# A change to a kernel

A Trainium2 kernel in raw Bass. Each change is traced through the code before it is run; then its result is given, and at the end why.

## The inputs

From the reference program:

~~~python
kernel_name = 'mk_cond_seq_d1_seqx_r8_09b598'
~~~

The reference program's inputs, by name, type and shape:

~~~text
x: float32 [128, 32, 128]
itok_B_6_14: int32 [128]
L0_cond_ln_g: float32 [128]
L0_cond_ln_b: float32 [128]
L0_cond_subj_emb: float32 [32, 64]
L0_cond_hyp_w1: float32 [64, 128]
L0_cond_hyp_b1: float32 [128]
L0_cond_hyp_w2: float32 [128, 128]
L0_cond_hyp_b2: float32 [128]
L0_cond_sty_w1: float32 [128, 64]
L0_cond_sty_b1: float32 [64]
L0_cond_sty_w2: float32 [64, 256]
L0_cond_sty_b2: float32 [256]
L0_cond_router_w: float32 [128, 8]
L0_cond_exp_w1: float32 [8, 128, 512]
L0_cond_exp_b1: float32 [8, 512]
L0_cond_exp_w2: float32 [8, 512, 128]
L0_cond_exp_b2: float32 [8, 128]
~~~

## The kernel

This version passes the check below. Parts that the changes do not touch are left out, as marked.

~~~python
import concourse.bass as bass
from concourse import mybir
from contextlib import ExitStack
B, T, D = 128, 32, 128
E, FF = 8, 512
SE, SH, S2 = 64, 128, 64
P = 128
FC = FF // P
TOPK = 2
GROUP_T = (12, 20)
GROUPS = len(GROUP_T)
T0 = (0, 12, 32)
LOAD_T = 8
CHUNK = 4
NCH = T // CHUNK
ROW = D + 2
MIN_TILES = [TOPK * n * B // P for n in GROUP_T]
TILES = [m + E - 1 for m in MIN_TILES]
NT = sum(TILES)
REGION = [n * B + P for n in GROUP_T]
GROUP_ROWS = [E * r + (E - 1) * P for r in REGION]
GROUP_AT = [0, GROUP_ROWS[0]]
TABLE_ROWS = sum(GROUP_ROWS)
AHEAD = 10
SPREAD = TILES[0] - 6
MEAN_PE, VAR_PE = 5, 5
NOWHERE = 1 << 20
RING = 8
EPS_LN, EPS_IN, EPS_SP = 1e-5, 1e-8, 1e-8
BIG = 1e30
def later(i, n):
    return i >= n if isinstance(i, int) else True
def is_tile(i):
    return 0 <= i < NT if isinstance(i, int) else True
def each_tile(eng, n_tiles, step):
    for k in range(RING):
        step(0, k)
    with eng.Fori(1, NT // RING, 1) as turn:
        for k in range(RING):
            step(turn, k)
    for i in range(NT // RING * RING, n_tiles):
        step(i // RING, i % RING)
def conditional_moe_kernel(nc, x, ids, ln_g, ln_b, subj_emb, hyp_w1, hyp_b1, hyp_w2, hyp_b2,
                           sty_w1, sty_b1, sty_w2, sty_b2, router_w, exp_w1, exp_b1, exp_w2, exp_b2, out):
    fp32, f32r, i32 = mybir.dt.float32, mybir.dt.float32r, mybir.dt.int32
    ALU, ACT, AX = mybir.AluOpType, mybir.ActivationFunctionType, mybir.AxisListType
    ctx = ExitStack()
    with ctx:
        def sb(name, shape, dt=fp32):
            return ctx.enter_context(nc.sbuf_tensor(name, shape, dt))
        def sem(name):
            return ctx.enter_context(nc.semaphore(name))
        rows = nc.dram_tensor("rows", [TABLE_ROWS, ROW], fp32, kind="Internal").ap()
        results = nc.dram_tensor("results", [TOPK * B * T, D], fp32, kind="Internal").ap()
        X = sb("X", [P, T, D])
        Z = sb("Z", [P, T, D])
        Q = sb("Q", [P, T, D])
        H = sb("H", [P, T, ROW])
        raw2 = Z[:, :, :].rearrange("p t d -> p (t d)")
        W1h, W1l = sb("W1h", [P, E * FF], f32r), sb("W1l", [P, E * FF], f32r)
        W2 = sb("W2", [P, E * FC, 2, D], f32r)
        B1 = sb("B1", [P, E * FF])
        raw1 = B1[:, :]
        B2 = sb("B2", [P, E * D], f32r)
        pick2 = sb("pick2", [P, P], f32r)
        pickf = sb("pickf", [P, P])
        ident = sb("ident", [P, P])
        lower = sb("lower", [P, P])
        ones = sb("ones", [P, max(GROUP_T) * E])
# ... lines 70 to 91 left out
        mk = sb("mk", [P, TOPK, T * E])
        rt = sb("rt", [P, 6, T * E])
        rs = sb("rs", [P, 12, T])
        gate = sb("gate", [P, TOPK, T])
# ... lines 96 to 107 left out
        at_i = sb("at_i", [1, max(TILES)], i32)
        tn = sb("tn", [1, 4, max(TILES)])
        row_of = sb("row_of", [1, NT], i32)
        expert_of = sb("expert_of", [1, NT], i32)
        expert2_of = sb("expert2_of", [1, NT], i32)
        fill_at = sb("fill_at", [1, GROUPS * E], i32)
        tile_in = sb("tile_in", [P, RING, ROW])
        hTh, hTl = sb("hTh", [P, 2, P], f32r), sb("hTl", [P, 2, P], f32r)
        hid = sb("hid", [P, 2, FF])
        b2raw = hid[:, :, :].rearrange("p n f -> p (n f)")[:, 0:E * D]
        gTh, gTl = sb("gTh", [P, 2, FF], f32r), sb("gTl", [P, 2, FF], f32r)
        y = sb("y", [P, 4, D])
        ps = ctx.enter_context(nc.psum_tensor("ps", [P, 8, 512], fp32))
        pSeT, pHyp1, pHyp2, pSty1 = ps[0:SE, 0, 0:P], ps[0:SH, 0, P:2 * P], ps[0:SH, 0, 2 * P:3 * P], ps[0:S2, 0, 3 * P:4 * P]
        pSty = ps[:, 1, 0:2 * D]
        pMean, pVar = ps[:, 2, :], ps[:, 3, :]
        pLogit = ps[:, 1, 2 * D:2 * D + T * E]
        pCount = ps[:, 0, 0:2 * GROUPS * E]
        pHT = [ps[:, 4 + n, :] for n in range(4)]
        pHid, pGT = [ps[:, n, :] for n in range(2)], [ps[:, 2 + n, :] for n in range(2)]
        pTile, pY = [ps[:, 4 + n, 0:P] for n in range(2)], [ps[:, 6 + n, 0:2 * D] for n in range(2)]
        x_in = [sem(f"x_in{c}") for c in range(T // LOAD_T)]
        ids_in, se_in, style_in, norm_in = sem("ids_in"), sem("se_in"), sem("style_in"), sem("norm_in")
        w1_in, w2_in, b1_in, b2_in = sem("w1_in"), sem("w2_in"), sem("b1_in"), sem("b2_in")
        ident_ready, consts, b2_zero = sem("ident_ready"), sem("consts"), sem("b2_zero")
# ... lines 133 to 140 left out
        h_ready, hT_ps, hT_sb, logit_ps = sem("h_ready"), sem("hT_ps"), sem("hT_sb"), sem("logit_ps")
        d_ready, exp_ready, runs_ready, count_ps = sem("d_ready"), sem("exp_ready"), sem("runs_ready"), sem("count_ps")
        second_ready = sem("second_ready")
        place_ready, gate_ready, fill_ready, tiles_ready = (
            sem(n) for n in ("place_ready", "gate_ready", "fill_ready", "tiles_ready"))
        w1_hi, w1_lo, w2_hi, w2_lo, b2_hi, b2_lo = (
            sem(n) for n in ("w1_hi", "w1_lo", "w2_hi", "w2_lo", "b2_hi", "b2_lo"))
        sent = [[sem(f"sent{c}_{k}") for k in range(TOPK)] for c in range(NCH)]
        filled = [sem(f"filled{g}") for g in range(GROUPS)]
        loaded = [sem(f"loaded{n}") for n in range(RING)]
        returned = [sem(f"returned{n}") for n in range(4)]
        to_return = sem("to_return")
        tile_ps, tile_hi, tile_lo = sem("tile_ps"), sem("tile_hi"), sem("tile_lo")
        hid_ps, hid_sb, g_ps, g_hi, g_lo, y_ps, y_half, y_sb = (
            sem(n) for n in ("hid_ps", "hid_sb", "g_ps", "g_hi", "g_lo", "y_ps", "y_half", "y_sb"))
        back_in = [[sem(f"back{c}_{k}") for k in range(TOPK)] for c in range(NCH)]
        sum_ready, out_early, out_ready, out_done = (
            sem(n) for n in ("sum_ready", "out_early", "out_ready", "out_done"))
        block = ctx.enter_context(nc.Block())
        def times_returned(turn, k):
            return 16 * (2 * turn + k // 4 + 1)
        chunks_of = [range(T0[g] // CHUNK, T0[g + 1] // CHUNK) for g in range(GROUPS)]
        res = results.rearrange("(k b t) d -> k b t d", k=TOPK, b=B)
        @block.sync
        def _(sp):
            for c in range(T // LOAD_T):
                t = slice(c * LOAD_T, (c + 1) * LOAD_T)
                sp.dma_start(X[:, t, :], x[:, t, :]).then_inc(x_in[c], 16)
            sp.wait_ge(style_in, 16 * 8)
            sp.wait_ge(se_in, 16)
            sp.dma_start(raw1.rearrange("d (e f) -> d e f", e=E), exp_w1.rearrange("e d f -> d e f")).then_inc(w1_in, 16)
            sp.wait_ge(b2_zero, 1)
            for r in (64, 96):
                sp.dma_start(b2raw[r:r + 1, :], exp_b2.rearrange("(a e) d -> a (e d)", a=1)).then_inc(b2_in, 16)
            def fill(g):
                sp.wait_ge(fill_ready, g + 1)
                for n in range(E - 1):
                    r = GROUP_AT[g] + E * REGION[g] + n * P
                    sp.dma_start(rows[r:r + P, :], filling[:, :]).then_inc(filled[g], 16)
                for e in range(E):
                    j = g * E + e
                    r = sp.value_load(fill_at[0:1, j:j + 1], min_val=0, max_val=TABLE_ROWS - P)
                    sp.dma_start(rows[bass.ds(r, P), :], filling[:, :]).then_inc(filled[g], 16)
            sp.wait_ge(consts, 1)
            fill(0)
            sp.wait_ge(h_ready, NCH)
            sp.dma_start(raw2.rearrange("p (n d) -> p n d", d=D),
                         exp_w2.rearrange("e (c p) d -> p (e c) d", p=P)).then_inc(w2_in, 16)
            fill(1)
            def load(turn, k):
                i = turn * RING + k
                r = sp.value_load(row_of[0:1, bass.ds(i, 1)], min_val=0, max_val=TABLE_ROWS - P)
                if later(turn, 1):
                    sp.wait_ge(returned[k % 4], times_returned(turn - 1, k))
                sp.dma_start(tile_in[:, k, :], rows[bass.ds(r, P), :]).then_inc(loaded[k], 16)
            def loads(first, last):
                lo, hi = max(-(-first // RING), 1), last // RING
                for i in range(first, min(lo * RING, last)):
                    load(i // RING, i % RING)
                if hi > lo:
                    with sp.Fori(lo, hi, 1) as turn:
                        for k in range(RING):
                            load(turn, k)
                for i in range(max(hi, lo) * RING, last):
                    load(i // RING, i % RING)
            def group_written(g):
                for c in chunks_of[g]:
                    for k in range(TOPK):
                        sp.wait_ge(sent[c][k], 16 * CHUNK)
                sp.wait_ge(filled[g], 16 * (2 * E - 1))
            def results_back(g):
                for c in chunks_of[g]:
                    t = slice(c * CHUNK, (c + 1) * CHUNK)
                    sp.dma_start(Z[:, t, :], res[0][:, t, :]).then_inc(back_in[c][0], 16)
                    sp.dma_start(Q[:, t, :], res[1][:, t, :]).then_inc(back_in[c][1], 16)
            def put_out(c):
                t = slice(c * CHUNK, (c + 1) * CHUNK)
                sp.dma_start(out[:, t, :], X[:, t, :]).then_inc(out_done, 16)
            sp.wait_ge(tiles_ready, 1)
            group_written(0)
            loads(0, TILES[0])
            sp.wait_ge(tiles_ready, 2)
            group_written(1)
            early = NT // RING * RING - 2 * RING
            loads(TILES[0], early)
            for n in range(4):
                sp.wait_ge(returned[n], 16 * len(range(n, TILES[0], 4)))
            sp.wait_ge(w2_lo, 1)
            results_back(0)
            loads(early, NT)
            for n, c in enumerate(chunks_of[0]):
                sp.wait_ge(out_early, n + 1)
                put_out(c)
            for n in range(4):
                sp.wait_ge(returned[n], 16 * len(range(n, NT, 4)))
            results_back(1)
            for n, c in enumerate(chunks_of[1]):
# ... lines 238 to 241 left out
        def _(pool):
            steps = [0]
            def settle(ins):
                steps[0] += 1
                ins.then_inc(pool_step, 1)
                pool.wait_ge(pool_step, steps[0])
# ... lines 248 to 252 left out
            pool.indirect_dma_start(out=se[:, :], out_offset=None, in_=subj_emb[:, :],
                                    in_offset=bass.IndirectOffsetOnAxis(ap=idx[:, 0:1], axis=0)).then_inc(se_in, 16)
            pool.memset(lower[:, :], 1.0)
            pool.memset(scan[:, :], 0.0)
            pool.memset(pickf[:, :], 0.0)
            pool.memset(b2raw, 0.0).then_inc(b2_zero, 1)
            settle(pool.memset(filling[:, :], 0.0))
            for r in (64, 96):
                settle(pool.memset(pickf[r:r + 1, :], 1.0))
            pool.iota(filling[:, D + 1:D + 2].bitcast(i32), [[0, 1]], base=NOWHERE, channel_multiplier=0)
            pool.affine_select(out=lower[:, :], in_=lower[:, :], compare_op=ALU.is_gt, fill=0.0,
                               base=0, pattern=[[1, P]], channel_multiplier=-1)
# ... lines 265 to 267 left out
            settle(pool.iota(tie_i[:, :], [[-1, E]], base=E, channel_multiplier=0))
            pool.tensor_copy(at[:, :], at_i[:, :])
            pool.tensor_copy(first[:, :], first_i[:, :])
            pool.tensor_copy(pick2[:, :], pickf[:, :])
            pool.tensor_copy(tie[:, :], tie_i[:, :]).then_inc(consts, 1)
            settle(pool.iota(H[:, :, D + 1:D + 2].bitcast(i32), [[1, T], [0, 1]], base=0, channel_multiplier=T))
            def send(t, k):
                pool.indirect_dma_start(out=rows[:, :], out_offset=bass.IndirectOffsetOnAxis(ap=place[:, k, t:t + 1], axis=0),
                                        in_=H[:, t, :], in_offset=None).then_inc(sent[t // CHUNK][k], 16)
            def turn_over(c):
                pool.wait_ge(sent[c][0], 16 * CHUNK)
                t = slice(c * CHUNK, (c + 1) * CHUNK)
                pool.iota(H[:, t, D + 1:D + 2].bitcast(i32), [[1, CHUNK], [0, 1]], base=B * T + c * CHUNK, channel_multiplier=T)
                settle(pool.tensor_copy(H[:, t, D:D + 1], gate[:, 1, t].rearrange("p (t a) -> p t a", a=1)))
# ... lines 282 to 293 left out
            def give_back(turn, k):
                i = turn * RING + k
                pool.wait_ge(y_sb, i + 1)
                if not isinstance(i, int):
                    pool.sem_inc(to_return, 1)
                pool.indirect_dma_start(out=results[:, :],
                                        out_offset=bass.IndirectOffsetOnAxis(ap=tile_in[:, k, D + 1:D + 2].bitcast(i32), axis=0),
                                        in_=y[:, k % 4, :], in_offset=None,
                                        bounds_check=limit, oob_is_err=False).then_inc(returned[k % 4], 16)
# ... lines 303 to 312 left out
            with pool.Fori(-(-TILES[0] // RING), NT // RING - 1, 1) as turn:
                for k in range(RING):
                    give_back(turn, k)
            for i in range(last_turns, NT):
                give_back(i // RING, i % RING)
                n, which = divmod(i - last_turns - 4, 2)
                if 0 <= n < len(chunks_of[0]):
# ... lines 320 to 328 left out
        def _(act):
# ... lines 330 to 341 left out
            def layer_sd(c):
                t = slice(c * LOAD_T, (c + 1) * LOAD_T)
                act.wait_ge(var_ready, c + 1)
                act.activation(st[:, 2, t], st[:, 1, t], ACT.Sqrt).then_inc(sd_ready, 1)
            def layer_norm(c):
                act.wait_ge(rsd_ready, c + 1)
                for t in range(c * LOAD_T + LOAD_T // 2, (c + 1) * LOAD_T):
                    last = act.activation(Z[:, t, :], X[:, t, :], ACT.Identity, scale=st[:, 3, t:t + 1], bias=st[:, 5, t:t + 1])
                last.then_inc(z_act, 1)
# ... lines 351 to 376 left out
            def turned_out(g):
                for n in chunks_of[g]:
                    act.wait_ge(hT_ps, n + 1)
                    act.activation(Q[:, 4 * n:4 * n + 4, :], pHT[n % 4].rearrange("p (t d) -> p t d", d=P), ACT.Copy).then_inc(hT_sb, 1)
            def exponentials(g):
                te = slice(T0[g] * E, T0[g + 1] * E)
                t = slice(T0[g], T0[g + 1])
                act.wait_ge(d_ready, g + 1)
                act.activation(rt[:, 1, te], rt[:, 0, te], ACT.Exp)
                act.wait_ge(second_ready, g + 1)
                act.activation(rs[:, 8, t], rs[:, 2, t], ACT.Exp).then_inc(exp_ready, 1)
            act.wait_ge(var_ps, 1)
            act.wait_ge(vt_ready, 1)
            turned_out(0)
            exponentials(0)
            act.wait_ge(b2_in, 16 * 2)
            act.activation(B2[:, :], b2raw, ACT.Copy).then_inc(b2_hi, 1)
            act.wait_ge(w1_in, 16)
            act.activation(W1h[:, :], raw1, ACT.Copy).then_inc(w1_hi, 1)
            turned_out(1)
            exponentials(1)
            act.wait_ge(w1_lo, 1)
            act.dma_start(B1[:, :], exp_b1.rearrange("(a e) f -> a (e f)", a=1).to_broadcast([P, E * FF])).then_inc(b1_in, 16)
            act.wait_ge(w2_in, 16)
            act.activation(W2[:, :, 0, :], raw2.rearrange("p (n d) -> p n d", d=D), ACT.Copy).then_inc(w2_hi, 1)
            def step(turn, k):
                i = turn * RING + k
                if is_tile(i):
                    act.wait_ge(tile_ps, i + 1)
                    if later(i, 2):
                        act.wait_ge(hid_ps, i - 1)
                    act.activation(hTh[:, k % 2, :], pTile[k % 2], ACT.Copy).then_inc(tile_hi, 1)
                if is_tile(i - 2):
                    act.wait_ge(g_ps, i - 1)
                    if later(i, 4):
                        act.wait_ge(y_ps, i - 3)
                    act.activation(gTh[:, k % 2, :], pGT[k % 2], ACT.Relu).then_inc(g_hi, 1)
                if is_tile(i - 3):
                    m = k - 3
                    act.wait_ge(y_ps, i - 2)
                    if later(i, 7):
                        act.wait_ge(returned[m % 4], 16 * (2 * turn + (m + 8) // 4 - 2))
                    act.activation(y[:, m % 4, :], pY[m % 2][:, 0:D], ACT.Copy, scale=tile_in[:, m % RING, D:D + 1]).then_inc(y_half, 1)
            each_tile(act, NT + 3, step)
        @block.vector
        def _(dve):
            steps = [0]
            def settle(ins):
                steps[0] += 1
                ins.then_inc(dve_step, 1)
                dve.wait_ge(dve_step, steps[0])
            def over_t(ap, n):
                return ap.rearrange("p (a d) -> p a d", a=1).to_broadcast([P, n, D])
            def over_e(ap, n):
                return ap.rearrange("p (t a) -> p t a", a=1).to_broadcast([P, n, E])
            V = nc.vector
            MEAN, VAR, SD, RSD, TMP, MRSD = range(6)
# ... lines 434 to 495 left out
            def make_h(n):
                t = slice(4 * n, 4 * n + 4)
                settle(V.tensor_tensor(H[:, t, 0:D], Z[:, t, :], over_t(co[:, A, :], 4), ALU.mult))
                V.tensor_tensor(H[:, t, 0:D], H[:, t, 0:D], over_t(co[:, C, :], 4), ALU.add).then_inc(h_ready, 1)
            D0, EX, S0, D1, GE, S1 = range(6)
            def route(g):
# ... lines 502 to 506 left out
                J = slice(g * E, (g + 1) * E)
# ... lines 508 to 534 left out
                dve.wait_ge(count_ps, g + 1)
                V.tensor_tensor(cnt[:, 2, J], cnt[:, 1, J], pCount[:, J], ALU.add)
                settle(V.reciprocal(rs[:, 9, ts], rs[:, 7, ts]))
                V.tensor_tensor(gate[:, 1, ts], rs[:, 6, ts], rs[:, 9, ts], ALU.mult)
                V.tensor_tensor(H[:, ts, D], rs[:, 5, ts], rs[:, 9, ts], ALU.mult).then_inc(gate_ready, 1)
                settle(V.tensor_tensor(both_g.rearrange("p (j t) -> p j t", t=n), scan_g.rearrange("p (j t) -> p j t", t=n),
                                       cnt[:, 2, J].rearrange("p (j a) -> p j a", a=1).to_broadcast([P, E, n]), ALU.add))
# ... lines 542 to 544 left out
                settle(V.tensor_reduce(rs[:, 11, ts], te(rt[:, S1, :]), AX.X, ALU.add))
                V.tensor_copy(place[:, 0, ts], rs[:, 10, ts]).then_inc(place_ready, 1)
                V.tensor_copy(place[:, 1, ts], rs[:, 11, ts]).then_inc(place_ready, 1)
            def list_tiles(g):
                J = slice(g * E, (g + 1) * E)
                total = pCount[0:1, GROUPS * E + g * E:GROUPS * E + (g + 1) * E]
                settle(V.scalar_tensor_tensor(tt[:, 5, J], first[0:1, J], 1.0, total, ALU.add, ALU.add))
                V.tensor_copy(fill_at[:, J], tt[:, 5, J]).then_inc(fill_ready, 1)
                settle(V.tensor_scalar(tt[:, 0, J], total, float(P - 1), None, ALU.add))
                settle(V.tensor_copy(tt_i[:, 0, J], tt[:, 0, J]))
                settle(V.tensor_scalar(tt_i[:, 1, J], tt_i[:, 0, J], P.bit_length() - 1, P.bit_length() - 1,
                                       ALU.logical_shift_right, ALU.logical_shift_left))
                settle(V.tensor_copy(tt[:, 2, J], tt_i[:, 1, J]))
                V.tensor_scalar(tt[:, 4, J], tt[:, 2, J], -1.0, float(REGION[g]), ALU.mult, ALU.add)
                settle(V.tensor_tensor_scan(tt[:, 3, J], ones[0:1, 0:E], tt[:, 2, J], 0.0, ALU.mult, ALU.add))
                z = slice(g * E + E - 1, g * E + E)
                settle(V.scalar_tensor_tensor(tt[:, 4, z], tt[:, 3, z], float(-P * MIN_TILES[g]), tt[:, 4, z], ALU.add, ALU.add))
                m = TILES[g]
                ie = lambda ap: ap[:, 0:m * E].rearrange("p (i e) -> p i e", e=E)
                per_tile = at[:, 0:m].rearrange("p (i a) -> p i a", a=1).to_broadcast([1, m, E])
                per_expert = lambda a: tt[:, a, J].rearrange("p (a e) -> p a e", a=1).to_broadcast([1, m, E])
                settle(V.tensor_tensor(ie(tw[:, 0, :]), per_tile, per_expert(3), ALU.is_ge))
                settle(V.tensor_tensor(ie(tw[:, 1, :]), ie(tw[:, 0, :]), per_expert(4), ALU.mult))
                V.tensor_reduce(tn[:, 0, 0:m], ie(tw[:, 0, :]), AX.X, ALU.add)
                settle(V.tensor_reduce(tn[:, 1, 0:m], ie(tw[:, 1, :]), AX.X, ALU.add))
                tiles = slice(sum(TILES[:g]), sum(TILES[:g + 1]))
                V.tensor_scalar(tn[:, 2, 0:m], tn[:, 0, 0:m], float(E - 1), float(FF), ALU.min, ALU.mult)
                settle(V.scalar_tensor_tensor(tn[:, 3, 0:m], tn[:, 1, 0:m], float(GROUP_AT[g]), at[:, 0:m], ALU.add, ALU.add))
                V.tensor_copy(expert_of[:, tiles], tn[:, 2, 0:m])
                V.tensor_scalar(expert2_of[:, tiles], tn[:, 2, 0:m], 2.0, None, ALU.mult)
                V.tensor_copy(row_of[:, tiles], tn[:, 3, 0:m]).then_inc(tiles_ready, 1)
                dve.wait_ge(tiles_ready, g + 1)
            dve.wait_ge(consts, 1)
            ahead = T0[1] // CHUNK + 2
# ... lines 579 to 581 left out
            for n in range(ahead, NCH):
                make_h(n)
            list_tiles(0)
            dve.wait_ge(w1_hi, 1)
            V.tensor_tensor(W1l[:, :], raw1, W1h[:, :].bitcast(fp32), ALU.subtract).then_inc(w1_lo, 1)
            route(1)
            list_tiles(1)
            dve.wait_ge(b2_hi, 1)
            V.tensor_tensor(B2[96:97, :], b2raw[96:97, :], B2[96:97, :].bitcast(fp32), ALU.subtract).then_inc(b2_lo, 1)
            dve.wait_ge(w2_hi, 1)
            V.tensor_tensor(W2[:, :, 1, :], raw2.rearrange("p (n d) -> p n d", d=D), W2[:, :, 0, :].bitcast(fp32), ALU.subtract).then_inc(w2_lo, 1)
            dve.wait_ge(b1_in, 16)
            def step(turn, k):
                i = turn * RING + k
                if is_tile(i):
                    dve.wait_ge(tile_hi, i + 1)
                    V.tensor_tensor(hTl[:, k % 2, :], pTile[k % 2], hTh[:, k % 2, :].bitcast(fp32), ALU.subtract).then_inc(tile_lo, 1)
                if is_tile(i - 1):
                    w = dve.value_load(expert_of[0:1, bass.ds(i - 1, 1)], min_val=0, max_val=(E - 1) * FF)
                    dve.wait_ge(hid_ps, i)
                    if later(i, 3):
                        dve.wait_ge(g_ps, i - 2)
                    V.tensor_tensor(hid[:, (k - 1) % 2, :], pHid[(k - 1) % 2], B1[:, bass.ds(w, FF)], ALU.add).then_inc(hid_sb, 1)
                if is_tile(i - 2):
                    dve.wait_ge(g_hi, i - 1)
                    V.scalar_tensor_tensor(gTl[:, k % 2, :], pGT[k % 2], 0.0, gTh[:, k % 2, :].bitcast(fp32), ALU.max, ALU.subtract).then_inc(g_lo, 1)
                if is_tile(i - 3):
                    m = k - 3
                    dve.wait_ge(y_half, i - 2)
                    V.scalar_tensor_tensor(y[:, m % 4, :], pY[m % 2][:, D:2 * D], tile_in[:, m % RING, D:D + 1], y[:, m % 4, :],
                                           ALU.mult, ALU.add).then_inc(y_sb, 1)
            each_tile(dve, NT + 3, step)
            for c in chunks_of[1]:
                t = slice(c * CHUNK, (c + 1) * CHUNK)
                dve.wait_ge(back_in[c][0], 16)
# ... lines 617 to 620 left out
        def _(pe):
# ... lines 622 to 628 left out
            def sum_z(n):
                pe.wait_ge(z_act if n % 2 else z_ready, n // 2 + 1)
                return mm(pMean, ident[:, :], Z[:, 4 * n:4 * n + 4, :].rearrange("p t d -> p (t d)"), start=(n == 0), stop=(n == MEAN_PE - 1))
# ... lines 632 to 640 left out
            mm(pSty, sty1T[:, :], w_sty2[:, :], start=True, stop=False)
            mm(pSty, ones[0:1, 0:P], b_sty2[:, :], start=False, stop=True).then_inc(sty_ps, 1)
            for n in range(VAR_PE):
                pe.wait_ge(sq_ready, n + 1)
                last = mm(pVar, ident[:, :], Q[:, 4 * n:4 * n + 4, :].rearrange("p t d -> p (t d)"), start=(n == 0), stop=(n == VAR_PE - 1))
            last.then_inc(var_ps, 1)
            def turn_h(n):
                pe.wait_ge(h_ready, n + 1)
                if n >= 4:
                    pe.wait_ge(hT_sb, n - 3)
                for a in range(4):
                    last = nc.tensor.transpose(pHT[n % 4][:, a * P:(a + 1) * P], H[:, 4 * n + a, 0:D], ident[:, :])
                last.then_inc(hT_ps, 1)
            def logits(n):
                pe.wait_ge(hT_sb, n + 1)
                for t in range(4 * n, 4 * n + 4):
                    last = mm(pLogit[:, t * E:(t + 1) * E], Q[:, t, :], w_router[:, :], start=True, stop=True)
                return last
            pe.wait_ge(consts, 1)
            def counts(g):
                pe.wait_ge(runs_ready, g + 1)
                mm(pCount[:, g * E:(g + 1) * E], lower[:, :], cnt[:, 0, g * E:(g + 1) * E], start=True, stop=True)
                mm(pCount[:, (GROUPS + g) * E:(GROUPS + g + 1) * E], ones[:, 0:P], cnt[:, 0, g * E:(g + 1) * E],
                   start=True, stop=True).then_inc(count_ps, 1)
            pe.wait_ge(norm_in, 16 * 3)
            for g in range(GROUPS):
# ... lines 667 to 669 left out
                        logits(n - 1)
                logits(chunks_of[g][-1]).then_inc(logit_ps, 1)
                counts(g)
            pe.wait_ge(tiles_ready, 2)
            pe.wait_ge(w1_hi, 1)
            pe.wait_ge(w1_lo, 1)
            pe.wait_ge(b2_lo, 1)
            def weights_of(i):
                return pe.value_load(expert2_of[0:1, bass.ds(i, 1)], min_val=0, max_val=(E - 1) * 2 * FF)
            def turn_rows(turn, k):
                i = turn * RING + k
                pe.wait_ge(loaded[k], 16 * (turn + 1))
                if later(i, 2):
                    pe.wait_ge(tile_lo, i - 1)
                nc.tensor.transpose(pTile[k % 2], tile_in[:, k, 0:D], ident[:, :]).then_inc(tile_ps, 1)
            def first_product(i, k, w2):
                w = w2 // 2
                pe.wait_ge(tile_hi, i + 1)
                if later(i, 2):
                    pe.wait_ge(hid_sb, i - 1)
                mm(pHid[k % 2], hTh[:, k % 2, :], W1h[:, bass.ds(w, FF)], start=True, stop=False)
                mm(pHid[k % 2], hTh[:, k % 2, :], W1l[:, bass.ds(w, FF)], start=False, stop=False)
                pe.wait_ge(tile_lo, i + 1)
                mm(pHid[k % 2], hTl[:, k % 2, :], W1h[:, bass.ds(w, FF)], start=False, stop=True).then_inc(hid_ps, 1)
            def turn_hidden(i, k):
                pe.wait_ge(hid_sb, i + 1)
                if later(i, 2):
                    pe.wait_ge(g_lo, i - 1)
                for c in range(FC):
                    last = nc.tensor.transpose(pGT[k % 2][:, c * P:(c + 1) * P], hid[:, k % 2, c * P:(c + 1) * P], ident[:, :])
                last.then_inc(g_ps, 1)
            W2_flat = W2[:, :, :, :].rearrange("p n h d -> p (n h d)")
            def second_product(i, k, w2):
                pe.wait_ge(g_hi, i + 1)
                if later(i, 2):
                    pe.wait_ge(y_sb, i - 1)
                for c in range(FC):
                    mm(pY[k % 2], gTh[:, k % 2, c * P:(c + 1) * P], W2_flat[:, bass.ds(w2 + c * 2 * D, 2 * D)], start=(c == 0), stop=False)
                mm(pY[k % 2][:, 0:D], pick2[:, :], B2[:, bass.ds(w2 // 8, D)], start=False, stop=False)
                pe.wait_ge(g_lo, i + 1)
                for c in range(FC):
                    last = mm(pY[k % 2][:, 0:D], gTl[:, k % 2, c * P:(c + 1) * P], W2_flat[:, bass.ds(w2 + c * 2 * D, D)], start=False, stop=(c == FC - 1))
                last.then_inc(y_ps, 1)
            held = {}
            def step(turn, k):
                i = turn * RING + k
                if k == 0:
                    held.clear()
                if is_tile(i):
                    turn_rows(turn, k)
                if is_tile(i - 1):
                    if k - 1 not in held:
                        held[k - 1] = weights_of(i - 1)
                    first_product(i - 1, k - 1, held[k - 1])
                if is_tile(i) and k < RING - 1:
                    held[k] = weights_of(i)
                if is_tile(i - 3) and k - 3 not in held:
                    held[k - 3] = weights_of(i - 3)
                if is_tile(i - 2):
                    turn_hidden(i - 2, k)
                if is_tile(i - 3):
                    if isinstance(i, int) and i == 3:
                        pe.wait_ge(w2_lo, 1)
                    second_product(i - 3, k - 3, held[k - 3])
            each_tile(pe, NT + 3, step)
_INS = ['x', 'itok_B_6_14', 'L0_cond_ln_g', 'L0_cond_ln_b', 'L0_cond_subj_emb', 'L0_cond_hyp_w1', 'L0_cond_hyp_b1',
        'L0_cond_hyp_w2', 'L0_cond_hyp_b2', 'L0_cond_sty_w1', 'L0_cond_sty_b1', 'L0_cond_sty_w2', 'L0_cond_sty_b2',
        'L0_cond_router_w', 'L0_cond_exp_w1', 'L0_cond_exp_b1', 'L0_cond_exp_w2', 'L0_cond_exp_b2']
def kernel(**inputs):
# ... lines 739 to 744 left out
    for name in _INS:
        a = _np.ascontiguousarray(inputs[name])
        arrays[f"in_{name}_dram"] = a
        args.append(nc.dram_tensor(f"in_{name}_dram", a.shape, _mybir.dt.from_np(a.dtype), kind="ExternalInput").ap())
    args.append(nc.dram_tensor("out_0_dram", (B, T, D), _mybir.dt.float32, kind="ExternalOutput").ap())
# ... lines 750 to 753 left out
~~~

## The check

Each version is built for the chip and then run in the instruction-level simulator with its race detector on. The run must end, and the outputs must be finite and agree with the reference within bounds. A version can fail by a data race, a semaphore race, a deadlock, NaN or inf, wrong values, a read of memory that it has not written, or a refusal by the build. The simulator fills memory that was never written with NaN and refuses most reads of bytes that still belong to an earlier tile.

## Change 1, to the kernel above

~~~diff
--- before.py
+++ after.py
@@ -7,9 +7,9 @@
 P = 128
 FC = FF // P
 TOPK = 2
-GROUP_T = (12, 20)
+GROUP_T = (16, 16)
 GROUPS = len(GROUP_T)
-T0 = (0, 12, 32)
+T0 = (0, 16, 32)
 LOAD_T = 8
 CHUNK = 4
 NCH = T // CHUNK
@@ -42,7 +42,7 @@
         step(i // RING, i % RING)
 def conditional_moe_kernel(nc, x, ids, ln_g, ln_b, subj_emb, hyp_w1, hyp_b1, hyp_w2, hyp_b2,
                            sty_w1, sty_b1, sty_w2, sty_b2, router_w, exp_w1, exp_b1, exp_w2, exp_b2, out):
-    fp32, f32r, i32 = mybir.dt.float32, mybir.dt.float32r, mybir.dt.int32
+    fp32, i32 = mybir.dt.float32, mybir.dt.int32
     ALU, ACT, AX = mybir.AluOpType, mybir.ActivationFunctionType, mybir.AxisListType
     ctx = ExitStack()
     with ctx:
@@ -56,14 +56,13 @@
         Z = sb("Z", [P, T, D])
         Q = sb("Q", [P, T, D])
         H = sb("H", [P, T, ROW])
-        raw2 = Z[:, :, :].rearrange("p t d -> p (t d)")
-        W1h, W1l = sb("W1h", [P, E * FF], f32r), sb("W1l", [P, E * FF], f32r)
-        W2 = sb("W2", [P, E * FC, 2, D], f32r)
-        B1 = sb("B1", [P, E * FF])
-        raw1 = B1[:, :]
-        B2 = sb("B2", [P, E * D], f32r)
-        pick2 = sb("pick2", [P, P], f32r)
-        pickf = sb("pickf", [P, P])
+        W1 = sb("W1", [P, E * FF])
+        W2 = sb("W2", [P, E * FC * D])
+        b1raw = sb("b1raw", [E * FC, P])
+        B1 = sb("B1", [P, E * FC])
+        B2 = sb("B2", [CHUNK * E, CHUNK, D])
+        both_gates = sb("both_gates", [P, 2, T * E])
+        gatesT = sb("gatesT", [CHUNK * E, NCH, P])
         ident = sb("ident", [P, P])
         lower = sb("lower", [P, P])
         ones = sb("ones", [P, max(GROUP_T) * E])
@@ -108,14 +107,12 @@
         at_i = sb("at_i", [1, max(TILES)], i32)
         tn = sb("tn", [1, 4, max(TILES)])
         row_of = sb("row_of", [1, NT], i32)
+        bias_of = sb("bias_of", [1, NT], i32)
         expert_of = sb("expert_of", [1, NT], i32)
-        expert2_of = sb("expert2_of", [1, NT], i32)
         fill_at = sb("fill_at", [1, GROUPS * E], i32)
         tile_in = sb("tile_in", [P, RING, ROW])
-        hTh, hTl = sb("hTh", [P, 2, P], f32r), sb("hTl", [P, 2, P], f32r)
-        hid = sb("hid", [P, 2, FF])
-        b2raw = hid[:, :, :].rearrange("p n f -> p (n f)")[:, 0:E * D]
-        gTh, gTl = sb("gTh", [P, 2, FF], f32r), sb("gTl", [P, 2, FF], f32r)
+        hT = sb("hT", [P, 2, P])
+        hid = sb("hid", [P, 2, FC, P])
         y = sb("y", [P, 4, D])
         ps = ctx.enter_context(nc.psum_tensor("ps", [P, 8, 512], fp32))
         pSeT, pHyp1, pHyp2, pSty1 = ps[0:SE, 0, 0:P], ps[0:SH, 0, P:2 * P], ps[0:SH, 0, 2 * P:3 * P], ps[0:S2, 0, 3 * P:4 * P]
@@ -124,8 +121,10 @@
         pLogit = ps[:, 1, 2 * D:2 * D + T * E]
         pCount = ps[:, 0, 0:2 * GROUPS * E]
         pHT = [ps[:, 4 + n, :] for n in range(4)]
-        pHid, pGT = [ps[:, n, :] for n in range(2)], [ps[:, 2 + n, :] for n in range(2)]
-        pTile, pY = [ps[:, 4 + n, 0:P] for n in range(2)], [ps[:, 6 + n, 0:2 * D] for n in range(2)]
+        pHid = [ps[:, 2 * n:2 * n + 2, 0:2 * P].rearrange("p b (c r) -> p b c r", r=P) for n in range(2)]
+        pB1 = ps[:, 0, P:P + E * FC]
+        pGates = [ps[0:CHUNK * E, 2 + n, :] for n in range(2)]
+        pTile, pY = [ps[:, 4 + n, 0:P] for n in range(2)], [ps[:, 6 + n, 0:D] for n in range(2)]
         x_in = [sem(f"x_in{c}") for c in range(T // LOAD_T)]
         ids_in, se_in, style_in, norm_in = sem("ids_in"), sem("se_in"), sem("style_in"), sem("norm_in")
         w1_in, w2_in, b1_in, b2_in = sem("w1_in"), sem("w2_in"), sem("b1_in"), sem("b2_in")
@@ -143,16 +142,16 @@
         second_ready = sem("second_ready")
         place_ready, gate_ready, fill_ready, tiles_ready = (
             sem(n) for n in ("place_ready", "gate_ready", "fill_ready", "tiles_ready"))
-        w1_hi, w1_lo, w2_hi, w2_lo, b2_hi, b2_lo = (
-            sem(n) for n in ("w1_hi", "w1_lo", "w2_hi", "w2_lo", "b2_hi", "b2_lo"))
+        b1_ps, b1_sb, gates_ready, gatesT_ps, gatesT_sb, x_ps, x_biased = (
+            sem(n) for n in ("b1_ps", "b1_sb", "gates_ready", "gatesT_ps", "gatesT_sb", "x_ps", "x_biased"))
         sent = [[sem(f"sent{c}_{k}") for k in range(TOPK)] for c in range(NCH)]
         filled = [sem(f"filled{g}") for g in range(GROUPS)]
         loaded = [sem(f"loaded{n}") for n in range(RING)]
         returned = [sem(f"returned{n}") for n in range(4)]
         to_return = sem("to_return")
-        tile_ps, tile_hi, tile_lo = sem("tile_ps"), sem("tile_hi"), sem("tile_lo")
-        hid_ps, hid_sb, g_ps, g_hi, g_lo, y_ps, y_half, y_sb = (
-            sem(n) for n in ("hid_ps", "hid_sb", "g_ps", "g_hi", "g_lo", "y_ps", "y_half", "y_sb"))
+        tile_ps, tile_sb, hid_ps, hid_sb, y_ps, y_sb = (
+            sem(n) for n in ("tile_ps", "tile_sb", "hid_ps", "hid_sb", "y_ps", "y_sb"))
+        to_bias = sem("to_bias")
         back_in = [[sem(f"back{c}_{k}") for k in range(TOPK)] for c in range(NCH)]
         sum_ready, out_early, out_ready, out_done = (
             sem(n) for n in ("sum_ready", "out_early", "out_ready", "out_done"))
@@ -168,10 +167,12 @@
                 sp.dma_start(X[:, t, :], x[:, t, :]).then_inc(x_in[c], 16)
             sp.wait_ge(style_in, 16 * 8)
             sp.wait_ge(se_in, 16)
-            sp.dma_start(raw1.rearrange("d (e f) -> d e f", e=E), exp_w1.rearrange("e d f -> d e f")).then_inc(w1_in, 16)
+            sp.dma_start(W1[:, :].rearrange("d (e f) -> d e f", e=E), exp_w1.rearrange("e d f -> d e f")).then_inc(w1_in, 16)
+            sp.dma_start(b1raw[:, :], exp_b1.rearrange("e (c p) -> (e c) p", p=P)).then_inc(b1_in, 16)
             sp.wait_ge(b2_zero, 1)
-            for r in (64, 96):
-                sp.dma_start(b2raw[r:r + 1, :], exp_b2.rearrange("(a e) d -> a (e d)", a=1)).then_inc(b2_in, 16)
+            for t in range(CHUNK):
+                sp.dma_start(B2[t * E:(t + 1) * E, t, :], exp_b2).then_inc(b2_in, 16)
+            sp.dma_start(W2[:, :].rearrange("p (n d) -> p n d", d=D), exp_w2.rearrange("e (c p) d -> p (e c) d", p=P)).then_inc(w2_in, 16)
             def fill(g):
                 sp.wait_ge(fill_ready, g + 1)
                 for n in range(E - 1):
@@ -183,9 +184,6 @@
                     sp.dma_start(rows[bass.ds(r, P), :], filling[:, :]).then_inc(filled[g], 16)
             sp.wait_ge(consts, 1)
             fill(0)
-            sp.wait_ge(h_ready, NCH)
-            sp.dma_start(raw2.rearrange("p (n d) -> p n d", d=D),
-                         exp_w2.rearrange("e (c p) d -> p (e c) d", p=P)).then_inc(w2_in, 16)
             fill(1)
             def load(turn, k):
                 i = turn * RING + k
@@ -225,7 +223,6 @@
             loads(TILES[0], early)
             for n in range(4):
                 sp.wait_ge(returned[n], 16 * len(range(n, TILES[0], 4)))
-            sp.wait_ge(w2_lo, 1)
             results_back(0)
             loads(early, NT)
             for n, c in enumerate(chunks_of[0]):
@@ -254,11 +251,8 @@
                                     in_offset=bass.IndirectOffsetOnAxis(ap=idx[:, 0:1], axis=0)).then_inc(se_in, 16)
             pool.memset(lower[:, :], 1.0)
             pool.memset(scan[:, :], 0.0)
-            pool.memset(pickf[:, :], 0.0)
-            pool.memset(b2raw, 0.0).then_inc(b2_zero, 1)
+            pool.memset(B2[:, :, :], 0.0).then_inc(b2_zero, 1)
             settle(pool.memset(filling[:, :], 0.0))
-            for r in (64, 96):
-                settle(pool.memset(pickf[r:r + 1, :], 1.0))
             pool.iota(filling[:, D + 1:D + 2].bitcast(i32), [[0, 1]], base=NOWHERE, channel_multiplier=0)
             pool.affine_select(out=lower[:, :], in_=lower[:, :], compare_op=ALU.is_gt, fill=0.0,
                                base=0, pattern=[[1, P]], channel_multiplier=-1)
@@ -268,7 +262,6 @@
             settle(pool.iota(tie_i[:, :], [[-1, E]], base=E, channel_multiplier=0))
             pool.tensor_copy(at[:, :], at_i[:, :])
             pool.tensor_copy(first[:, :], first_i[:, :])
-            pool.tensor_copy(pick2[:, :], pickf[:, :])
             pool.tensor_copy(tie[:, :], tie_i[:, :]).then_inc(consts, 1)
             settle(pool.iota(H[:, :, D + 1:D + 2].bitcast(i32), [[1, T], [0, 1]], base=0, channel_multiplier=T))
             def send(t, k):
@@ -313,6 +306,7 @@
             with pool.Fori(-(-TILES[0] // RING), NT // RING - 1, 1) as turn:
                 for k in range(RING):
                     give_back(turn, k)
+            pool.wait_ge(x_biased, NCH)
             for i in range(last_turns, NT):
                 give_back(i // RING, i % RING)
                 n, which = divmod(i - last_turns - 4, 2)
@@ -389,35 +383,31 @@
             act.wait_ge(vt_ready, 1)
             turned_out(0)
             exponentials(0)
-            act.wait_ge(b2_in, 16 * 2)
-            act.activation(B2[:, :], b2raw, ACT.Copy).then_inc(b2_hi, 1)
-            act.wait_ge(w1_in, 16)
-            act.activation(W1h[:, :], raw1, ACT.Copy).then_inc(w1_hi, 1)
+            act.wait_ge(b1_ps, 1)
+            act.activation(B1[:, :], pB1, ACT.Copy).then_inc(b1_sb, 1)
             turned_out(1)
             exponentials(1)
-            act.wait_ge(w1_lo, 1)
-            act.dma_start(B1[:, :], exp_b1.rearrange("(a e) f -> a (e f)", a=1).to_broadcast([P, E * FF])).then_inc(b1_in, 16)
-            act.wait_ge(w2_in, 16)
-            act.activation(W2[:, :, 0, :], raw2.rearrange("p (n d) -> p n d", d=D), ACT.Copy).then_inc(w2_hi, 1)
+            for n in range(2):
+                act.wait_ge(gatesT_ps, n + 1)
+                act.activation(gatesT[:, 4 * n:4 * n + 4, :], pGates[n].rearrange("p (n b) -> p n b", b=P), ACT.Copy).then_inc(gatesT_sb, 1)
+            for n in range(NCH):
+                act.wait_ge(x_ps, n + 1)
+                act.activation(X[:, 4 * n:4 * n + 4, :], pHT[n % 4].rearrange("p (t d) -> p t d", d=D), ACT.Copy).then_inc(x_biased, 1)
+            act.wait_ge(tiles_ready, GROUPS)
+            act.wait_ge(b1_sb, 1)
             def step(turn, k):
                 i = turn * RING + k
-                if is_tile(i):
-                    act.wait_ge(tile_ps, i + 1)
-                    if later(i, 2):
-                        act.wait_ge(hid_ps, i - 1)
-                    act.activation(hTh[:, k % 2, :], pTile[k % 2], ACT.Copy).then_inc(tile_hi, 1)
-                if is_tile(i - 2):
-                    act.wait_ge(g_ps, i - 1)
-                    if later(i, 4):
-                        act.wait_ge(y_ps, i - 3)
-                    act.activation(gTh[:, k % 2, :], pGT[k % 2], ACT.Relu).then_inc(g_hi, 1)
-                if is_tile(i - 3):
-                    m = k - 3
-                    act.wait_ge(y_ps, i - 2)
-                    if later(i, 7):
-                        act.wait_ge(returned[m % 4], 16 * (2 * turn + (m + 8) // 4 - 2))
-                    act.activation(y[:, m % 4, :], pY[m % 2][:, 0:D], ACT.Copy, scale=tile_in[:, m % RING, D:D + 1]).then_inc(y_half, 1)
-            each_tile(act, NT + 3, step)
+                if is_tile(i - 1):
+                    b = act.value_load(bias_of[0:1, bass.ds(i - 1, 1)], min_val=0, max_val=(E - 1) * FC)
+                    if later(i, 3):
+                        act.wait_ge(y_ps, i - 2)
+                    for c in range(FC):
+                        if c % 2 == 0:
+                            act.wait_ge(hid_ps, 2 * i - 1 + c // 2)
+                            act.sem_inc(to_bias, 1)
+                        last = act.activation(hid[:, (k - 1) % 2, c, :], pHid[(k - 1) % 2][:, c // 2, c % 2, :], ACT.Relu, bias=B1[:, bass.ds(b + c, 1)])
+                    last.then_inc(hid_sb, 1)
+            each_tile(act, NT + 1, step)
         @block.vector
         def _(dve):
             steps = [0]
@@ -535,6 +525,7 @@
                 dve.wait_ge(count_ps, g + 1)
                 V.tensor_tensor(cnt[:, 2, J], cnt[:, 1, J], pCount[:, J], ALU.add)
                 settle(V.reciprocal(rs[:, 9, ts], rs[:, 7, ts]))
+                V.tensor_tensor(gate[:, 0, ts], rs[:, 5, ts], rs[:, 9, ts], ALU.mult)
                 V.tensor_tensor(gate[:, 1, ts], rs[:, 6, ts], rs[:, 9, ts], ALU.mult)
                 V.tensor_tensor(H[:, ts, D], rs[:, 5, ts], rs[:, 9, ts], ALU.mult).then_inc(gate_ready, 1)
                 settle(V.tensor_tensor(both_g.rearrange("p (j t) -> p j t", t=n), scan_g.rearrange("p (j t) -> p j t", t=n),
@@ -570,8 +561,8 @@
                 tiles = slice(sum(TILES[:g]), sum(TILES[:g + 1]))
                 V.tensor_scalar(tn[:, 2, 0:m], tn[:, 0, 0:m], float(E - 1), float(FF), ALU.min, ALU.mult)
                 settle(V.scalar_tensor_tensor(tn[:, 3, 0:m], tn[:, 1, 0:m], float(GROUP_AT[g]), at[:, 0:m], ALU.add, ALU.add))
-                V.tensor_copy(expert_of[:, tiles], tn[:, 2, 0:m])
-                V.tensor_scalar(expert2_of[:, tiles], tn[:, 2, 0:m], 2.0, None, ALU.mult)
+                V.tensor_scalar(bias_of[:, tiles], tn[:, 2, 0:m], float(FC) / FF, None, ALU.mult)
+                V.tensor_scalar(expert_of[:, tiles], tn[:, 2, 0:m], 1.0, None, ALU.mult)
                 V.tensor_copy(row_of[:, tiles], tn[:, 3, 0:m]).then_inc(tiles_ready, 1)
                 dve.wait_ge(tiles_ready, g + 1)
             dve.wait_ge(consts, 1)
@@ -582,35 +573,27 @@
             for n in range(ahead, NCH):
                 make_h(n)
             list_tiles(0)
-            dve.wait_ge(w1_hi, 1)
-            V.tensor_tensor(W1l[:, :], raw1, W1h[:, :].bitcast(fp32), ALU.subtract).then_inc(w1_lo, 1)
             route(1)
+            te = lambda ap: ap.rearrange("p (t e) -> p t e", e=E)
+            V.tensor_tensor(te(both_gates[:, 1, :]), te(mk[:, 1, :]), over_e(gate[:, 1, :], T), ALU.mult)
+            settle(V.tensor_tensor(te(both_gates[:, 0, :]), te(mk[:, 0, :]), over_e(gate[:, 0, :], T), ALU.mult))
+            V.tensor_tensor(both_gates[:, 0, :], both_gates[:, 0, :], both_gates[:, 1, :], ALU.add).then_inc(gates_ready, 1)
             list_tiles(1)
-            dve.wait_ge(b2_hi, 1)
-            V.tensor_tensor(B2[96:97, :], b2raw[96:97, :], B2[96:97, :].bitcast(fp32), ALU.subtract).then_inc(b2_lo, 1)
-            dve.wait_ge(w2_hi, 1)
-            V.tensor_tensor(W2[:, :, 1, :], raw2.rearrange("p (n d) -> p n d", d=D), W2[:, :, 0, :].bitcast(fp32), ALU.subtract).then_inc(w2_lo, 1)
-            dve.wait_ge(b1_in, 16)
             def step(turn, k):
                 i = turn * RING + k
                 if is_tile(i):
-                    dve.wait_ge(tile_hi, i + 1)
-                    V.tensor_tensor(hTl[:, k % 2, :], pTile[k % 2], hTh[:, k % 2, :].bitcast(fp32), ALU.subtract).then_inc(tile_lo, 1)
-                if is_tile(i - 1):
-                    w = dve.value_load(expert_of[0:1, bass.ds(i - 1, 1)], min_val=0, max_val=(E - 1) * FF)
-                    dve.wait_ge(hid_ps, i)
-                    if later(i, 3):
-                        dve.wait_ge(g_ps, i - 2)
-                    V.tensor_tensor(hid[:, (k - 1) % 2, :], pHid[(k - 1) % 2], B1[:, bass.ds(w, FF)], ALU.add).then_inc(hid_sb, 1)
+                    dve.wait_ge(tile_ps, i + 1)
+                    if later(i, 2):
+                        dve.wait_ge(hid_ps, 2 * i - 2)
+                    V.tensor_copy(hT[:, k % 2, :], pTile[k % 2]).then_inc(tile_sb, 1)
                 if is_tile(i - 2):
-                    dve.wait_ge(g_hi, i - 1)
-                    V.scalar_tensor_tensor(gTl[:, k % 2, :], pGT[k % 2], 0.0, gTh[:, k % 2, :].bitcast(fp32), ALU.max, ALU.subtract).then_inc(g_lo, 1)
-                if is_tile(i - 3):
-                    m = k - 3
-                    dve.wait_ge(y_half, i - 2)
-                    V.scalar_tensor_tensor(y[:, m % 4, :], pY[m % 2][:, D:2 * D], tile_in[:, m % RING, D:D + 1], y[:, m % 4, :],
-                                           ALU.mult, ALU.add).then_inc(y_sb, 1)
-            each_tile(dve, NT + 3, step)
+                    m = k - 2
+                    dve.wait_ge(y_ps, i - 1)
+                    if later(i, 6):
+                        dve.wait_ge(returned[m % 4], 16 * (2 * turn + (m + 8) // 4 - 2))
+                    V.tensor_scalar(y[:, m % 4, :], pY[m % 2], tile_in[:, m % RING, D:D + 1], None, ALU.mult).then_inc(y_sb, 1)
+            each_tile(dve, NT + 2, step)
+            dve.wait_ge(x_biased, NCH)
             for c in chunks_of[1]:
                 t = slice(c * CHUNK, (c + 1) * CHUNK)
                 dve.wait_ge(back_in[c][0], 16)
@@ -644,6 +627,8 @@
                 pe.wait_ge(sq_ready, n + 1)
                 last = mm(pVar, ident[:, :], Q[:, 4 * n:4 * n + 4, :].rearrange("p t d -> p (t d)"), start=(n == 0), stop=(n == VAR_PE - 1))
             last.then_inc(var_ps, 1)
+            pe.wait_ge(b1_in, 16)
+            nc.tensor.transpose(pB1, b1raw[:, :], ident[0:E * FC, 0:E * FC]).then_inc(b1_ps, 1)
             def turn_h(n):
                 pe.wait_ge(h_ready, n + 1)
                 if n >= 4:
@@ -670,45 +655,46 @@
                         logits(n - 1)
                 logits(chunks_of[g][-1]).then_inc(logit_ps, 1)
                 counts(g)
+            pe.wait_ge(gates_ready, 1)
+            for n in range(NCH):
+                last = nc.tensor.transpose(pGates[n // 4][:, n % 4 * P:(n % 4 + 1) * P],
+                                           both_gates[:, 0, n * CHUNK * E:(n + 1) * CHUNK * E], ident[:, :])
+                if n % 4 == 3:
+                    last.then_inc(gatesT_ps, 1)
+            pe.wait_ge(b2_in, 16 * CHUNK)
+            pe.wait_ge(hT_sb, NCH)
+            for n in range(NCH):
+                mm(pHT[n % 4], ident[:, :], X[:, 4 * n:4 * n + 4, :].rearrange("p t d -> p (t d)"), start=True, stop=False)
+                pe.wait_ge(gatesT_sb, n // 4 + 1)
+                mm(pHT[n % 4], gatesT[:, n, :], B2[:, :, :].rearrange("p t d -> p (t d)"), start=False, stop=True).then_inc(x_ps, 1)
+                if n + 1 >= 4:
+                    pe.wait_ge(x_biased, n - 2)
+            pe.wait_ge(x_biased, NCH)
             pe.wait_ge(tiles_ready, 2)
-            pe.wait_ge(w1_hi, 1)
-            pe.wait_ge(w1_lo, 1)
-            pe.wait_ge(b2_lo, 1)
+            pe.wait_ge(w1_in, 16)
+            pe.wait_ge(w2_in, 16)
             def weights_of(i):
-                return pe.value_load(expert2_of[0:1, bass.ds(i, 1)], min_val=0, max_val=(E - 1) * 2 * FF)
+                return pe.value_load(expert_of[0:1, bass.ds(i, 1)], min_val=0, max_val=(E - 1) * FF)
             def turn_rows(turn, k):
                 i = turn * RING + k
+                if later(i, 2):
+                    pe.wait_ge(tile_sb, i - 1)
                 pe.wait_ge(loaded[k], 16 * (turn + 1))
-                if later(i, 2):
-                    pe.wait_ge(tile_lo, i - 1)
                 nc.tensor.transpose(pTile[k % 2], tile_in[:, k, 0:D], ident[:, :]).then_inc(tile_ps, 1)
-            def first_product(i, k, w2):
-                w = w2 // 2
-                pe.wait_ge(tile_hi, i + 1)
+            def first_product(i, k, w):
                 if later(i, 2):
                     pe.wait_ge(hid_sb, i - 1)
-                mm(pHid[k % 2], hTh[:, k % 2, :], W1h[:, bass.ds(w, FF)], start=True, stop=False)
-                mm(pHid[k % 2], hTh[:, k % 2, :], W1l[:, bass.ds(w, FF)], start=False, stop=False)
-                pe.wait_ge(tile_lo, i + 1)
-                mm(pHid[k % 2], hTl[:, k % 2, :], W1h[:, bass.ds(w, FF)], start=False, stop=True).then_inc(hid_ps, 1)
-            def turn_hidden(i, k):
-                pe.wait_ge(hid_sb, i + 1)
-                if later(i, 2):
-                    pe.wait_ge(g_lo, i - 1)
+                pe.wait_ge(tile_sb, i + 1)
                 for c in range(FC):
-                    last = nc.tensor.transpose(pGT[k % 2][:, c * P:(c + 1) * P], hid[:, k % 2, c * P:(c + 1) * P], ident[:, :])
-                last.then_inc(g_ps, 1)
-            W2_flat = W2[:, :, :, :].rearrange("p n h d -> p (n h d)")
-            def second_product(i, k, w2):
-                pe.wait_ge(g_hi, i + 1)
+                    last = mm(pHid[k % 2][:, c // 2, c % 2, :], W1[:, bass.ds(w + c * P, P)], hT[:, k % 2, :], start=True, stop=True)
+                    if c % 2 == 1:
+                        last.then_inc(hid_ps, 1)
+            def second_product(i, k, w):
                 if later(i, 2):
                     pe.wait_ge(y_sb, i - 1)
+                pe.wait_ge(hid_sb, i + 1)
                 for c in range(FC):
-                    mm(pY[k % 2], gTh[:, k % 2, c * P:(c + 1) * P], W2_flat[:, bass.ds(w2 + c * 2 * D, 2 * D)], start=(c == 0), stop=False)
-                mm(pY[k % 2][:, 0:D], pick2[:, :], B2[:, bass.ds(w2 // 8, D)], start=False, stop=False)
-                pe.wait_ge(g_lo, i + 1)
-                for c in range(FC):
-                    last = mm(pY[k % 2][:, 0:D], gTl[:, k % 2, c * P:(c + 1) * P], W2_flat[:, bass.ds(w2 + c * 2 * D, D)], start=False, stop=(c == FC - 1))
+                    last = mm(pY[k % 2], hid[:, k % 2, c, :], W2[:, bass.ds(w + c * D, D)], start=(c == 0), stop=(c == FC - 1))
                 last.then_inc(y_ps, 1)
             held = {}
             def step(turn, k):
@@ -723,15 +709,11 @@
                     first_product(i - 1, k - 1, held[k - 1])
                 if is_tile(i) and k < RING - 1:
                     held[k] = weights_of(i)
-                if is_tile(i - 3) and k - 3 not in held:
-                    held[k - 3] = weights_of(i - 3)
                 if is_tile(i - 2):
-                    turn_hidden(i - 2, k)
-                if is_tile(i - 3):
-                    if isinstance(i, int) and i == 3:
-                        pe.wait_ge(w2_lo, 1)
-                    second_product(i - 3, k - 3, held[k - 3])
-            each_tile(pe, NT + 3, step)
+                    if k - 2 not in held:
+                        held[k - 2] = weights_of(i - 2)
+                    second_product(i - 2, k - 2, held[k - 2])
+            each_tile(pe, NT + 2, step)
 _INS = ['x', 'itok_B_6_14', 'L0_cond_ln_g', 'L0_cond_ln_b', 'L0_cond_subj_emb', 'L0_cond_hyp_w1', 'L0_cond_hyp_b1',
         'L0_cond_hyp_w2', 'L0_cond_hyp_b2', 'L0_cond_sty_w1', 'L0_cond_sty_b1', 'L0_cond_sty_w2', 'L0_cond_sty_b2',
         'L0_cond_router_w', 'L0_cond_exp_w1', 'L0_cond_exp_b1', 'L0_cond_exp_w2', 'L0_cond_exp_b2']
~~~

### Trace

1. The diff, in order.
- Constants: `GROUP_T` becomes (16, 16), `T0` (0, 16, 32); `f32r` goes.
- Buffers: W1, W2, b1raw, B1 `[P, 32]`, B2 `[32, 4, D]`, both_gates, gatesT, bias_of, hT and hid replace the split pairs and their aliases on Z, B1 and hid.
- PSUM: pHid[n] takes banks 2n and 2n+1, pB1 bank 0 columns 128..159, pGates banks 2 and 3, pY 128 columns of banks 6 and 7.
- Semaphores: the hi/lo set goes; b1_ps, b1_sb, gates_ready, gatesT_ps, gatesT_sb, x_ps, x_biased, tile_sb and to_bias arrive.
- SP: direct weight loads; the `h_ready` and `w2_lo` waits go.
- Pool: memset of B2, no pick2, wait on x_biased.
- ACT: copies of B1, gatesT and biased X; the loop does bias and Relu.
- DVE: gate[:, 0], both_gates, bias_of; the loop copies hT and scales y.
- PE: transposes of b1 and gates, X bias products, a two-product loop.

2. Sizes. MIN_TILES is 2·16·128/128 = 32, so TILES = 39 each and NT = 78, the same as the former 31 + 47. `ones` is 16·8 = 128 columns, exactly what `ones[:, 0:P]` needs. SPREAD is 33, early is 72 − 16 = 56. The Pool loop runs turns 5 to 7. SBUF use shrinks by tens of KiB per partition.

3. Does the Pool tail still cover group 0? The tail should begin at tile 64, as the Fori ends there. `divmod(i - last_turns - 4, 2)` gives n = 0..4 for i = 68..77; chunks_of[0] has four chunks, finished at i = 75. The bodies of `sends` and of that tail are left out.

4. Biases and weights. `exp_b1.rearrange("e (c p) -> (e c) p")` is `[32, 128]`. PE waits `b1_in` 16, transposes with a 32×32 identity into `[128, 32]`, and ACT waits `b1_ps` 1. B1[p, 4e+c] is then b1[e, 128c+p]. W1 and W2 are waited on by PE at 16. B2 is zeroed, SP waits `b2_zero`, and four DMAs raise b2_in to 64, PE's threshold. Block t holds b2 in rows 8t..8t+7, columns t.

5. Bank 0: can ACT's read of pB1 meet another engine there? ACT reads it after `exponentials(0)`. PE's `counts(0)` writes pCount in bank 0 after `runs_ready` 1, and DVE reads pCount after `count_ps` 1. Bytes are disjoint (0..31 against 128..159). No printed line orders ACT's read against either access; the deciding part of route is left out. The Trainium skill's PSUM page says two engines in one bank and quadrant at once collide even on disjoint columns. So an overlap in time is possible. ACT can start as soon as its exponentials finish, and its copy is only 32 columns; DVE's count read comes after further route work. This stays open as the chief risk. `start=True` in counts clears bits, not pB1's data, so the values survive.

6. Gates. gate[:, 0] is written in `route`; the settled `both_g` instruction and later ones follow before both_gates reads it. The first both_gates product precedes the settled second, and the add follows. The layout of mk is written in left-out lines; `te` needs (t e), which its T·E shape and the printed te slices fit. PE waits gates_ready, puts four transposes in bank 2, increments, then four in bank 3, while ACT copies bank 2. Chunk n holds columns 32n..32n+31, row 8t+e, matching B2.

7. X bias. PE waits hT_sb 8, so all pHT banks are free. n = 0..3 write banks 4..7; after n = 3 comes `x_biased` 1, freeing bank 4 for n = 4; after n = 6, x_biased 4 frees bank 7. ACT writes X chunk n after x_ps n+1, counted on the completed pair that read it. DVE is past make_h by h_ready, so the norm has used X. Pool and DVE both wait x_biased 8 before the printed final phases. gatesT_sb is 1 for n < 4 and 2 after.

8. Does removing `h_ready` or `w2_lo` expose Z? W2 no longer lives in Z. results_back(0) follows `tiles_ready` 2, which follows make_h on DVE and `count_ps` 2, hence PE's logits reads of Q. Closed by `sp.wait_ge(tiles_ready, 2)`.

9. First trips. Tile 0: PE waits loaded[0] 16, writes bank 4; DVE waits tile_ps 1 and copies to hT. At i = 1, PE waits tile_sb 1; four products go out, hid_ps reaching 1 after bank 0 and 2 after bank 1. ACT waits `2*i - 1 + c//2` = 1, then 2. So ACT reads bank 0 while PE writes bank 1. second_product(0) waits hid_sb 1; DVE waits y_ps 1 at i = 2.

10. Reuse. hT for tile i waits hid_ps 2i−2, all of tile i−2. pTile waits tile_sb i−1. pHid for tile j waits hid_sb j−1. hid for j = i−1 waits y_ps i−2 = j−1, so product j−2 is done. pY waits y_sb j−1. y[m % 4] waits 16·(2·turn + (m+8)//4 − 2): tile 4 (turn 0, m = 4) gives 16; tile 41 (turn 5, m = 1) gives 160 = 16·10, that is tile 37 being the tenth on slot 1. tile_in is reloaded after the return of tile i−8, itself after y_sb.

11. Tail. i = 72..79 on PE: at 78 first_product(77) uses held[5], read at 77; second(76) uses held[4]; at 79 second(77). At k = 0 held is cleared and keys −1 and −2 are read afresh. ACT ends at i = 78, DVE at 79; counts end at hid_ps 156, y_sb 78.

12. Indices and math. expert_of is 512e, bias_of 4e, b + c ≤ 31. W1 as stationary gives hidden units on partitions, so the B1 bias is per partition; hid as stationary with W2[:, 512e + 128c] gives rows by D. All are fp32. b2 enters once, through X. ACT's reads of bias_of follow tiles_ready 2. `to_bias` has no printed waiter.

13. Cycles? ACT's prologue needs PE's gates, those need route(1), which needs exponentials(1), earlier on ACT. PE's main loop waits x_biased 8, from ACT before its loop. Pool's wait comes after tile 63 and x_biased never depends on Pool's tail. No cycle in the printed lines.

14. Weighing. Loop counts, layouts and reuse all close. The one unclosed place is bank 0 shared by pB1 and pCount, disjoint in bytes and short; if it is judged by bank, it is a data race. The riskiest new access that does close is ACT's overwrite of X, closed by x_ps and the x_biased waits. The forecast is a pass, with the bank conflict as the alternative.

Verdict before the run: it passes the check (chance of passing: 73 in 100).

### Result

The version was refused by the build.

~~~text
AssertionError: a register-held lhsT / LDWEIGHTS address is not supported with float32 operands
  line 716, in _: each_tile(pe, NT + 2, step)
  line 37, in each_tile: step(0, k)
  line 709, in step: first_product(i - 1, k - 1, held[k - 1])
  line 689, in first_product: last = mm(pHid[k % 2][:, c // 2, c % 2, :], W1[:, bass.ds(w + c * P, P)], hT[:, k % 2, :], start=True, stop=True)
~~~

## Trying a fix

The build refuses an fp32 stationary operand whose address is in a register. The traceback names `step(0, k)` and `first_product(i - 1, k - 1, held[k - 1])`; at the first such call, w comes from `weights_of`, so `W1[:, bass.ds(w + c * P, P)]` as lhsT has no fixed address even for tile 0. The change turned the operands round: formerly `hTh` and `hTl` were stationary and the register-held weights were moving. Step 12 followed that layout but not the address. With W1 kept stationary, the repair must give PE the selected 512 columns at a fixed address. A two-slot copy by DVE keeps hidden units on partitions; making W1 moving would undo that. `second_product` keeps W2 moving and hid at a fixed slot; the printed transposes also have fixed addresses, so none needs mending.

~~~diff
--- before.py
+++ after.py
@@ -113,4 +113,5 @@
         tile_in = sb("tile_in", [P, RING, ROW])
         hT = sb("hT", [P, 2, P])
+        w1_now = sb("w1_now", [P, 2, FF])
         hid = sb("hid", [P, 2, FC, P])
         y = sb("y", [P, 4, D])
@@ -580,4 +581,5 @@
             V.tensor_tensor(both_gates[:, 0, :], both_gates[:, 0, :], both_gates[:, 1, :], ALU.add).then_inc(gates_ready, 1)
             list_tiles(1)
+            dve.wait_ge(w1_in, 16)
             def step(turn, k):
                 i = turn * RING + k
@@ -586,4 +588,6 @@
                     if later(i, 2):
                         dve.wait_ge(hid_ps, 2 * i - 2)
+                    w = dve.value_load(expert_of[0:1, bass.ds(i, 1)], min_val=0, max_val=(E - 1) * FF)
+                    V.tensor_copy(w1_now[:, k % 2, :], W1[:, bass.ds(w, FF)])
                     V.tensor_copy(hT[:, k % 2, :], pTile[k % 2]).then_inc(tile_sb, 1)
                 if is_tile(i - 2):
@@ -687,5 +691,5 @@
                 pe.wait_ge(tile_sb, i + 1)
                 for c in range(FC):
-                    last = mm(pHid[k % 2][:, c // 2, c % 2, :], W1[:, bass.ds(w + c * P, P)], hT[:, k % 2, :], start=True, stop=True)
+                    last = mm(pHid[k % 2][:, c // 2, c % 2, :], w1_now[:, k % 2, c * P:(c + 1) * P], hT[:, k % 2, :], start=True, stop=True)
                     if c % 2 == 1:
                         last.then_inc(hid_ps, 1)
~~~

PE now reads fixed slots. `hid_ps` at 2i−2 frees the slot that tile i−2 used; `tile_sb`, raised by the later DVE copy, publishes both copies; `w1_in` orders the load before them. The buffer takes 4 KiB per partition, less than the removed split weights. The build had stopped before anything ran, so the register-held ACT bias and step 5's shared bank 0 remain untested. These lower the odds, but a pass is likelier. Chance of passing: 74 in 100.

The patched version failed with a data race.

~~~text
PsumBankConflict: PSUM bank conflict (core 0): PE WRITE(ps) and the earlier Activation READ(ps) both use PSUM bank 0, partitions 0-31, and nothing orders them: the earlier instruction is Activation instruction #54 and engine PE is only synchronized with Activation instructions through #51. Two engines may not access one 2048-byte PSUM bank within the same 32-partition quadrant at the same time, reads included and whether or not their bytes overlap (here partitions 0-127 on Activation and 0-127 on PE): the bank is one single-ported RAM per partition and the hardware does not arbitrate. On trn2 the NEFF runs to completion and NRT reports TRAINIUM_NC_ERROR_TYPE_PSUM_COLLISION (NRT_EXEC_COMPLETED_WITH_ERR, code 1004), a colliding read can return corrupted data and a colliding Activation or DVE write is mostly dropped; measured for every pairing of a PE write, an Activation read or write and a DVE read or write in one block, clean across quadrants and across banks. Order the two with a semaphore wait, or put them on different banks. (neuron-cc's scheduler fences such pairs, in a pass conc
~~~

### A second try, on top of the first

The run shows the first fault gone, since the build passes; another that it hid now shows. Step 5 foresaw this one. The message, cut after "in a pass conc", names bank 0 with Activation #54 reading and PE writing, PE synchronized only through #51. Counting back in ACT's program, #54 is likely the `pB1` copy: #52 and #53 would be the two instructions of `exponentials(0)`, and #51 the last copy of `turned_out(0)`, which PE knows by `hT_sb`. The write is likely that of `counts(0)`. The repair chosen here is to order the copy before it, covering DVE's later `pCount` reads too. With the copy ahead of `turned_out(0)`, the `hT_sb` wait in `logits` before `counts(0)` supplies that without a new wait.

~~~diff
--- before.py
+++ after.py
@@ -383,8 +383,8 @@
             act.wait_ge(var_ps, 1)
             act.wait_ge(vt_ready, 1)
+            act.wait_ge(b1_ps, 1)
+            act.activation(B1[:, :], pB1, ACT.Copy).then_inc(b1_sb, 1)
             turned_out(0)
             exponentials(0)
-            act.wait_ge(b1_ps, 1)
-            act.activation(B1[:, :], pB1, ACT.Copy).then_inc(b1_sb, 1)
             turned_out(1)
             exponentials(1)
~~~

The last `logits` of group 0 waits `hT_sb` 4, which now implies that the bank 0 copy is done; DVE's count reads follow through `count_ps`. No cycle arises: `b1_ps` needs only `b1_in` and PE work already issued before `turn_h`, and SP issues that load early. The other printed banks are handed over by waits such as those on `hT_sb`, `x_biased`, `tile_sb`, `hid_sb` and `y_sb`. Whatever follows in the main loop or output is still unrun, so some risk remains. Chance of passing: 76 in 100.

The patched version passed the check.

The run confirms both cures together: the fixed-slot weights and the earlier `B1` copy pass, though the patched version was not run on a chip. The moved copy alone was not tested. Numbering ACT's instructions was a guess across left-out lines; that moving only the `pB1` copy cleared the message bears out that this copy was the read. ACT's first turned-out copy now waits for the bias load and transpose, and DVE copies weights for each tile. PE's `w1_in` wait and the argument `w` of `first_product` are left over.

## Why change 1 failed

The rule comes from the build: a float32 stationary operand needs an address fixed at build time. Before the change the register stood only on the moving side, as in `W1h[:, bass.ds(w, FF)]`.

The second rule is step 5's: two engines need an order between their accesses to one PSUM bank and quadrant, even on disjoint columns. Before the change there was no `pB1` to read beside the counts.

On a chip. The build refuses this version, so no program exists and nothing reaches a chip.

The trace in hindsight. Step 12 went wrong. It noted "W1 as stationary gives hidden units on partitions" and "All are fp32", and for this product checked only the mathematics and the index bound. That a register address is as legal for the stationary operand as for the moving one was assumed. No printed product of the starting kernel has `bass.ds` in the second place; comparing operand places would have raised the question.

Step 14 then called bank 0 "The one unclosed place", with no check of operand legality.

Step 5 was right about bank 0, but step 14 weighed the overlap as "disjoint in bytes and short" and still forecast a pass. The second run showed that neither helps without an order. In the patched version the `hT_sb` wait supplies it.

To carry over. When a rewrite swaps the matmul operands or changes their dtype, check each `bass.ds` address for which side it now stands on: here a register-held lhsT in float32 is refused, while the same kind of address as rhs is built in the patched version. When a new tile shares a PSUM bank and a 32-partition quadrant with another, find the wait that orders each pair of engines on it; disjoint columns do not replace that wait.
